# A change to a kernel

A Trainium2 kernel in raw Bass. Each change is traced through the code before it is run; then its result is given, and at the end why.

## The inputs

From the reference program:

~~~python
kernel_name = 'mk_xattn_ffn_d4_seqx_r8_f945d0'
~~~

The reference program's inputs, by name, type and shape:

~~~text
x: float32 [32, 128, 128]
ctx_768: float32 [32, 128, 96]
L0_xattn_Wv: float32 [64, 128]
L0_xattn_bv: float32 [64]
L0_xattn_Wt: float32 [64, 96]
L0_xattn_bt: float32 [64]
L0_ffn_router_w: float32 [8, 128]
L0_ffn_actor_w1: float32 [50, 128]
L0_ffn_actor_b1: float32 [50]
L0_ffn_actor_w2: float32 [6, 50]
L0_ffn_actor_b2: float32 [6]
L0_ffn_gate_w: float32 [8, 336, 128]
L0_ffn_up_w: float32 [8, 336, 128]
L0_ffn_down_w: float32 [8, 128, 336]
L1_xattn_Wq: float32 [128, 128]
L1_xattn_bq: float32 [128]
L1_xattn_Wk: float32 [96, 128]
L1_xattn_bk: float32 [128]
L1_xattn_Wv: float32 [96, 128]
L1_xattn_bv: float32 [128]
L1_ffn_Wr: float32 [128, 8]
L1_ffn_W1: float32 [8, 128, 512]
L1_ffn_W2: float32 [8, 512, 128]
L2_xattn_Wq: float32 [128, 128]
L2_xattn_bq: float32 [128]
L2_xattn_Wk: float32 [96, 128]
L2_xattn_bk: float32 [128]
L2_xattn_Wv: float32 [96, 128]
L2_xattn_bv: float32 [128]
L2_xattn_Wo: float32 [128, 128]
L2_xattn_bo: float32 [128]
L2_ffn_gate_W: float32 [8, 128]
L2_ffn_w1_e: float32 [8, 128, 512]
L2_ffn_w3_e: float32 [8, 128, 512]
L2_ffn_w2_e: float32 [8, 512, 128]
L2_ffn_w1_s: float32 [8, 128, 64]
L2_ffn_w3_s: float32 [8, 128, 64]
L2_ffn_w2_s: float32 [8, 64, 128]
L3_xattn_Wq: float32 [128, 128]
L3_xattn_bq: float32 [128]
L3_xattn_Wk: float32 [128, 96]
L3_xattn_bk: float32 [128]
L3_xattn_Wv: float32 [128, 96]
L3_xattn_bv: float32 [128]
L3_xattn_Wo: float32 [128, 128]
L3_xattn_bo: float32 [128]
L3_ffn_Wr: float32 [128, 8]
L3_ffn_br: float32 [8]
L3_ffn_W1: float32 [8, 128, 256]
L3_ffn_b1: float32 [8, 256]
L3_ffn_W2: float32 [8, 256, 128]
L3_ffn_b2: float32 [8, 128]
~~~

## The kernel

This version passes the check below. Parts that the changes do not touch are left out, as marked.

~~~python
from contextlib import ExitStack
import concourse.bass as bass
from concourse import mybir
ALU = mybir.AluOpType
ACT = mybir.ActivationFunctionType
AX = mybir.AxisListType
F32 = mybir.dt.float32
U32 = mybir.dt.uint32
P = 128
GROUPS = 8
T = 4
N = T * P
# ... lines 13 to 19 left out
LN_EPS, COS_EPS = 1e-5, 1e-8
# ... lines 21 to 34 left out
STEPS = GROUPS // 2
ROUNDS = [(1, 0), (1, 4), (2, 0), (2, 4), (3, 0), (3, 4)]
MAX_TILES = 40
LIST = STEPS * N
# ... lines 39 to 49 left out
ROUTED = [[(L, u, j) for j in range(MAX_TILES)] for u, (L, g0) in enumerate(ROUNDS)]
SHARED = [[(2, None, (g, t)) for g in range(g0, g0 + STEPS) for t in range(T)] for g0 in (0, 4)]
SEGMENTS = [ROUTED[0], ROUTED[1], SHARED[0], ROUTED[2], SHARED[1], ROUTED[3], ROUTED[4], ROUTED[5]]
TILES = [tile for segment in SEGMENTS for tile in segment]
FIRST = [sum(map(len, SEGMENTS[:k])) for k in range(len(SEGMENTS) + 1)]
ROUTED_NO = [sum(u is not None for _, u, _ in TILES[:n]) for n in range(len(TILES) + 1)]
GATED_NO = [sum(L == 2 for L, _, _ in TILES[:n]) for n in range(len(TILES) + 1)]
ROUND_END = [FIRST[k + 1] for k in (0, 1, 3, 5, 6, 7)]
# ... lines 58 to 64 stand in the diff
        self.per = [per] * units if isinstance(per, int) else list(per) + [0] * (units - len(per))
        self.base = [reps * sum(self.per[:L]) for L in range(units)]
    def at(self, layer, g, k):
        return g * self.per[layer] + (self.base[layer] + self.credit + k)
def build(nc, d, out):
    with ExitStack() as ctx:
# ... lines 71 to 74 left out
        def semaphore(name):
# ... lines 76 to 85 left out
        before = const[:, P + 4:P + 68].rearrange("p (e j) -> p e j", j=EXPERTS)
# ... lines 87 to 174 left out
        gate_back = sb("gate_back", [P, 2, T])
# ... lines 176 to 194 left out
        yg = ytmp
# ... lines 196 to 205 left out
        G, U, X = up[0:3]
# ... lines 207 to 223 left out
        proj_read = signal("proj_read", [4, 2, 2, 2])
        kv_read = signal("kv_read", [0, 1, 0, 0])
        kbd_done = signal("kbd_done", [0, 0, 1, 1])
# ... lines 227 to 234 left out
        xnT_done = norm_signals("xnT_done")
        x2T_done = signal("x2T_done", [1, 0, 1, 0])
# ... lines 237 to 251 left out
        aoT_done = signal("aoT_done", [0, 0, T, T])
        wo_done = signal("wo_done", [0, 0, 1, 1])
        bo_done = signal("bo_done", [0, 0, 1, 1])
        resid = signal("resid", 1)
        logits = signal("logits", 1)
        lg_done = signal("lg_done", 1)
# ... lines 258 to 278 left out
        rstep = signal("rstep", [0, 4, 4, 4])
# ... lines 280 to 282 left out
        gathered = [signal(f"gathered{s}", [0, 0, 16 * T, 16 * T, 16 * T]) for s in range(2)]
        cstep = signal("cstep", [0, 0, 1, 1, 1])
        combined = signal("combined", [0, 0, 1, 1, 1], 1)
        zeroed = semaphore("zeroed")
        xsT_psum, xsT_done = semaphore("xsT_psum"), semaphore("xsT_done")
        tile_g, tile_h = semaphore("tile_g"), semaphore("tile_h")
        tile_u, tile_t, tile_w = semaphore("tile_u"), semaphore("tile_t"), semaphore("tile_w")
# ... lines 290 to 295 left out
        def up_bank(L, i, which=0):
# ... lines 297 to 327 left out
        def around(S):
            n, r = divmod(S, PAIRS)
            group = lambda m: CHAIN[m] if 0 <= m < len(CHAIN) else None
            return group(n), group(n - 1), group(n + 1), r
# ... lines 332 to 341 left out
        def round_stored(eng, u):
            for r, stored in enumerate(y_stored):
                eng.wait_ge(stored, 16 * len(range(r, ROUTED_NO[ROUND_END[u]], RING)))
# ... lines 345 to 354 left out
        LN1, LN2 = 0, 1
        block = ctx.enter_context(nc.Block())
        @block.sync
        def _(sp):
# ... lines 359 to 417 left out
            def load_tile(n):
                L, u, j = TILES[n]
# ... lines 420 to 426 left out
            def load_weights(n):
                L, u, j = TILES[n]
# ... lines 429 to 482 left out
        def _(pe):
# ... lines 484 to 487 left out
            def transpose_norm(K, g, w):
                pe.wait_ge(xn_done[w].sem, xn_done[w].at(K, g, 1))
                rows, to = xn2 if K and w == LN2 else xn, D if K < 2 else X
                for t in range(T):
                    mm = pe.transpose(to[:, t * P:(t + 1) * P], rows[:, t, :], ident)
                mm.then_inc(xnT_psum[w].sem, 1)
# ... lines 494 to 507 left out
            def cosine_products(K, g):
                pe.wait_ge(proj_read.sem, proj_read.at(K, g, 4))
# ... lines 510 to 523 left out
            def scores1(g):
                pe.wait_ge(proj_read.sem, proj_read.at(1, g, 2))
# ... lines 526 to 540 left out
            def project_q(K, g):
                pe.wait_ge(xnT_done[LN1].sem, xnT_done[LN1].at(K, g, 1))
                pe.matmul(X[:, :], wq[:, K - 1, :], xnT[:, :], start=True, stop=True).then_inc(proj.sem, 1)
            def project_k(K, g):
                pe.wait_ge(proj_read.sem, proj_read.at(K, g, 1))
                pe.wait_ge(ctx2_loaded[g % 2], 16 * (CHAIN.index((K, g)) // 2 + 1))
                pe.matmul(X[:, :], wk[:, K - 1, :], ctxT2[:, g % 2, :], start=True, stop=True).then_inc(proj.sem, 1)
            def project_v(K, g):
                pe.wait_ge(kbd_done.sem, kbd_done.at(K, g, 1))
# ... lines 550 to 552 left out
            def scores(K, g, r):
                t = r // 2
                if r == 0:
                    pe.wait_ge(proj_read.sem, proj_read.at(K, g, 1))
                    pe.wait_ge(kbd_done.sem, kbd_done.at(K, g, 1))
# ... lines 558 to 564 left out
            def transpose_probs(K, g, r, i):
                q = 2 * r + i
                pe.wait_ge(exp_done.sem, exp_done.at(K, g, q + 1))
                pe.wait_ge(probT_done.sem, probT_done.at(K, g, q))
                for h in range(T):
                    mm = pe.transpose(B4[:, h, :], prob[:, q % 4, h, :], ident)
                mm.then_inc(probT_psum.sem, 1)
            def weigh_values(K, g, r):
                t = r // 2
                if r == 0:
                    pe.wait_ge(proj_read.sem, proj_read.at(K, g, 2))
                pe.wait_ge(probT_done.sem, probT_done.at(K, g, 2 * r + 2))
                if r % 2 == 0:
                    pe.wait_ge(ao_done.sem, ao_done.at(K, g, t))
                for i in range(2):
                    j = 2 * (r % 2) + i
                    cols = slice(32 * j, 32 * j + 32)
                    mm = pe.matmul(D[cols, :], va[:, g % 2, t, cols], probT[:, i, :, :].rearrange("p i q -> p (i q)"),
                                   start=True, stop=True)
                if r % 2:
                    mm.then_inc(av_done.sem, 1)
            def spread_sums(K, g, t):
                pe.wait_ge(rs_wide.sem, rs_wide.at(K, g, t + 1))
                pe.matmul(X[:, 0:P], rwide[:, t % 2, :], ident,
                          start=True, stop=True).then_inc(rs_psum.sem, 1)
            def project_out(K, g):
                pe.wait_ge(aoT_done.sem, aoT_done.at(K, g, T))
                for t in range(T):
                    mm = pe.matmul(X4[:, t, :], aoT[:, t * P:(t + 1) * P], wo[:, K - 2, :], start=True, stop=True)
                mm.then_inc(wo_done.sem, 1)
            def route(K, g):
                pe.wait_ge(xnT_done[LN2].sem, xnT_done[LN2].at(K, g, 1))
                if K == 2:
                    pe.wait_ge(x2T_done.sem, x2T_done.at(K, g, 1))
# ... lines 599 to 603 left out
            def places(K, g):
                pe.wait_ge(mask_done.sem, mask_done.at(K, g, 1))
                pe.sem_inc(alone, 1)
                to = D if K < 2 else X
                pe.matmul(to[:, 0:T * EXPERTS], earlier, mask[:, :, :].rearrange("p t e -> p (t e)"),
                          start=True, stop=True, skip_group_check=True)
                for t in range(T):
                    mm = pe.matmul(to[:, (t + 1) * EXPERTS:(T + 1) * EXPERTS].rearrange("p (u e) -> p u e", e=EXPERTS),
                                   ones[:, :], mask[:, t, :].unsqueeze(1).to_broadcast([P, T - t, EXPERTS]),
                                   start=False, stop=True, skip_group_check=True)
                mm.then_inc(place_psum.sem, 1)
# ... lines 615 to 648 left out
            def up_product(g, i):
                if i == 0:
                    pe.wait_ge(x2T_done.sem, x2T_done.at(0, g, 1))
# ... lines 652 to 676 left out
            def transpose_rows(n):
                r = ROUTED_NO[n]
                if n == 0 or TILES[n - 1][1] != TILES[n][1]:
# ... lines 680 to 685 left out
            def tile_up(n):
                L, u, j = TILES[n]
                w = weights_of(n)
                if u is None:
                    g, t = j
                    if t == 0:
                        pe.wait_ge(x2T_done.sem, x2T_done.at(2, g, 1))
                        pe.wait_ge(shared_loaded, 3 * 16)
                    rows = x2T[:, g % 4, t * P:(t + 1) * P]
                else:
                    r = ROUTED_NO[n]
                    pe.wait_ge(xsT_done, r + 1)
# ... lines 698 to 710 stand in the diff
                    mm.then_inc(tile_u, 1)
            def tile_down(n, turned):
                L, u, j = TILES[n]
                w = weights_of(n)
                pe.wait_ge(tile_h, n + 1)
                if n:
# ... lines 717 to 719 left out
                for c in range(HIDDEN[L] // P):
                    mm = pe.matmul(YT, hT[:, n % 2, c * P:(c + 1) * P],
                                   w[:, DOWN_AT[L] + c * P:DOWN_AT[L] + (c + 1) * P],
                                   start=(c == 0), stop=(c == HIDDEN[L] // P - 1))
                mm.then_inc(tile_y, 1)
            def tile_turns(turns):
                for down, rows, up_ in turns:
                    if down is not None:
                        tile_down(down, ROUTED_NO[down + DEPTH if rows is not None else
                                                  (up_ + 1 if up_ is not None else down + 1)])
                    if rows is not None and TILES[rows][1] is not None:
                        transpose_rows(rows)
                    if up_ is not None:
                        tile_up(up_)
            def step(g):
                if g < STEPS:
# ... lines 736 to 738 left out
                for turns, p in step_slots(g - STEPS):
                    tile_turns(turns)
                    pre(1, g, p)
            def slot(S):
                now, behind, ahead, r = around(S)
                last, _, _, rl = around(S - 1)
                first, second = slot_turns(S)
                if now:
# ... lines 747 to 807 stand in the diff
        @block.scalar
        def _(act):
            act.wait_ge(w_loaded, W0_DMAS)
            for K in (1, 2, 3):
                scale = float(P) ** -0.5 if K == 1 else float(HD) ** -0.5
                ins = act.activation(bqs[:, K - 1:K], bq[:, K - 1:K], ACT.Copy, scale=scale)
            ins.then_inc(started, 1)
            act.wait_ge(started, 2)
            def evacuate_norm(K, g, w):
                act.wait_ge(xnT_psum[w].sem, xnT_psum[w].at(K, g, 1))
                rows, out_ = (D, xnT) if K < 2 else (X, xnT2 if w == LN2 else xnT)
                act.activation(out_[:, :], rows[:, :], ACT.Copy).then_inc(xnT_done[w].sem, 1)
                if w == LN2 and K in (0, 2):
                    act.activation(x2T[:, g % 2 if K == 0 else g % 4, :], rows[:, :], ACT.Copy).then_inc(x2T_done.sem, 1)
            def read_projections(K, g):
                act.wait_ge(proj.sem, proj.at(K, g, 1))
                if K == 0:
                    act.activation(vT, D[0:HID0, :], ACT.Identity, bias=bv0[:, 0:1]).then_inc(proj_read.sem, 1)
                    act.activation(vsq, D[0:HID0, :], ACT.Square, bias=bv0[:, 0:1]).then_inc(proj_read.sem, 1)
                    act.wait_ge(proj.sem, proj.at(K, g, 2))
                    act.activation(tT, A[0:HID0, :], ACT.Copy).then_inc(proj_read.sem, 1)
                    act.activation(tsq, A[0:HID0, :], ACT.Square).then_inc(proj_read.sem, 1)
                    return
                act.activation(qT[:, 0, :], D[:, :], ACT.Identity, bias=bqs[:, K - 1:K], scale=float(P) ** -0.5)\
                    .then_inc(proj_read.sem, 1)
                act.wait_ge(proj.sem, proj.at(K, g, 2))
                act.activation(kT, A[:, :], ACT.Copy).then_inc(proj_read.sem, 1)
            def exponentials1(g):
                act.wait_ge(nmax_done.sem, nmax_done.at(1, g, 1))
                for t in range(T):
                    ins = act.activation(prob[:, 0, t, :], A4[:, t, :], ACT.Exp, bias=nmax[:, 0, t:t + 1],
                                         accum_out=sums[:, 0, t:t + 1])
                ins.then_inc(exp_done.sem, 1)
            def read_queries(K, g):
                act.wait_ge(proj.sem, proj.at(K, g, 1))
                act.activation(qT[:, g % 2, :], X[:, :], ACT.Identity, bias=bqs[:, K - 1:K], scale=float(HD) ** -0.5)\
                    .then_inc(proj_read.sem, 1)
            def spread_keys(K, g):
                act.wait_ge(proj.sem, proj.at(K, g, 2))
                for i in range(4):
                    ins = act.activation(kbd[:, g % 2, i, :], X[:, :], ACT.Copy, scale=head_mask[:, i:i + 1])
                ins.then_inc(kbd_done.sem, 1)
            def read_values(K, g):
                act.wait_ge(proj.sem, proj.at(K, g, 3))
                act.activation(va[:, g % 2, :, :], X4[:, :, :], ACT.Copy).then_inc(proj_read.sem, 1)
            def exponentials(K, g, r, i):
                q = 2 * r + i
                t, j = q // 4, q % 4
                act.wait_ge(nmax_done.sem, nmax_done.at(K, g, q + 1))
                for h in range(T):
                    ins = act.activation(prob[:, q % 4, h, :], scores_in[i][:, h, :], ACT.Exp, bias=nmax[:, i, h:h + 1],
                                         accum_out=sums[:, t % 2, T * j + h:T * j + h + 1])
                ins.then_inc(exp_done.sem, 1)
            def evacuate_probs(K, g, r, i):
                act.wait_ge(probT_psum.sem, probT_psum.at(K, g, 2 * r + i + 1))
                act.activation(probT[:, i, :, :], B4[:, :, :], ACT.Copy).then_inc(probT_done.sem, 1)
            def exp_logits(K, g):
                act.wait_ge(dl_done.sem, dl_done.at(K, g, 1))
                act.activation(ex[:, :, :], dl[:, :, :], ACT.Exp).then_inc(ex_done.sem, 1)
# ... lines 867 to 900 left out
            def tile_hidden(n):
                L = TILES[n][0]
                act.wait_ge(tile_g, n + 1)
                if L == 3:
                    for c in range(HIDDEN[L] // P):
                        ins = act.activation(hT[:, n % 2, c * P:(c + 1) * P], up_of(n)[:, c * P:(c + 1) * P], ACT.Relu,
                                             bias=weights_of(n)[:, B1_AT + c:B1_AT + c + 1])
                    ins.then_inc(tile_h, 1)
                elif L == 2:
                    act.activation(tg[:, n % 2, :], G[:, :], ACT.Tanh, scale=0.5).then_inc(tile_t, 1)
                else:
                    act.activation(hT[:, n % 2, :], up_of(n)[:, :], ACT.Relu).then_inc(tile_h, 1)
            def tile_turns(turns):
                for _, _, up_ in turns:
                    if up_ is not None:
                        tile_hidden(up_)
            def step(g):
                if g < STEPS:
                    for p in range(PRE_LEN[1]):
                        pre(1, g, p)
                    return
                for turns, p in step_slots(g - STEPS):
                    pre(1, g, p)
                    tile_turns(turns)
            def slot(S):
# ... lines 926 to 953 stand in the diff
        @block.vector
        def _(dve):
            dve.memset(ctxT2[C:C + 1, :, :], 1.0).then_inc(started, 1)
            dve.wait_ge(started, 2)
            dve.wait_ge(w_loaded, W0_DMAS)
# ... lines 959 to 961 left out
            def norm_moments(K, g, w):
                if w == LN1 and K == 1:
                    dve.wait_ge(x_added.sem, x_added.at(0, g, EXPERTS))
                if w == LN1 and K > 1:
                    dve.wait_ge(combined.sem, combined.at(K, g, 1))
                if w == LN2:
                    dve.wait_ge(resid.sem, resid.at(K, g, 1))
                dve.wait_ge(mom_done[w].sem, mom_done[w].at(K, g, 0))
                dve.sem_inc(alone, 1)
                for t in range(T):
                    ins = dve.bn_stats(stats[:, w, t, :], x[:, g, t, :])
                ins.then_inc(stats_done[w].sem, 1)
                dve.wait_ge(stats_done[w].sem, stats_done[w].at(K, g, 1))
                dve.sem_inc(alone, 1)
                for t in range(T):
                    ins = dve.bn_aggr(moments[:, w, t, :], stats[:, w, t, :])
                ins.then_inc(mom_done[w].sem, 1)
            def normalize(K, g, w):
                dve.wait_ge(rstd_done[w].sem, rstd_done[w].at(K, g, 1))
                rows = xn2 if K and w == LN2 else xn
                if K and w == LN2 and (K, g) != (1, 0):
                    dve.wait_ge(scattered.sem, scattered.at(K, g, 0))
                for t in range(T):
                    ins = dve.tensor_scalar(rows[:, t, :], x[:, g, t, :], moments[:, w, t, 0:1], rstd[:, w, t:t + 1],
                                            ALU.subtract, ALU.mult)
                ins.then_inc(xn_done[w].sem, 1)
            def cosine(K, g, p):
# ... lines 989 to 991 left out
                if p == 6:
                    dve.wait_ge(cos_psum.sem, cos_psum.at(K, g, 3))
                    for t in range(T):
                        ins = dve.tensor_scalar(rden[:, t, :], D4[:, t, :], norm[:, t:t + 1], 1.0 / COS_EPS,
                                                ALU.mult, ALU.min)
                    ins.then_inc(cos_dve.sem, 1)
                    dve.wait_ge(cos_dve.sem, cos_dve.at(K, g, 1))
                    dve.tensor_tensor(tmp[:, :, :], A4[:, :, :], rden, ALU.mult).then_inc(cos_dve.sem, 1)
                    dve.wait_ge(cos_dve.sem, cos_dve.at(K, g, 2))
                    dve.tensor_tensor(x[:, g, :, :], x[:, g, :, :], tmp[:, :, :], ALU.add).then_inc(resid.sem, 1)
# ... lines 1002 to 1014 left out
            def invert_sums(K, g, t):
                dve.wait_ge(exp_done.sem, exp_done.at(K, g, 4 * t + 4))
                dve.reciprocal(rsum[:, t % 2, :], sums[:, t % 2, :]).then_inc(rsum_done.sem, 1)
                dve.wait_ge(rsum_done.sem, rsum_done.at(K, g, t + 1))
                dve.tensor_copy(rwide[:, t % 2, :].rearrange("p (h d) -> p h d", d=HD),
                                rsum[:, t % 2, :].unsqueeze(2).to_broadcast([P, HEADS, HD])).then_inc(rs_wide.sem, 1)
            def pick_heads(K, g, t):
                dve.wait_ge(av_done.sem, av_done.at(K, g, t + 1))
                dve.tensor_tensor(ao[:, :, :], D4[:, :, :], head_mask.unsqueeze(2).to_broadcast([P, 4, P]),
                                  ALU.mult).then_inc(ao_done.sem, 1)
# ... lines 1025 to 1030 stand in the diff
            def add_attention(K, g):
                dve.wait_ge(wo_done.sem, wo_done.at(K, g, 1))
                dve.wait_ge(bo_done.sem, bo_done.at(K, g, 1))
                dve.tensor_tensor(x[:, g, :, :], x[:, g, :, :], X4[:, :, :], ALU.add).then_inc(resid.sem, 1)
            def add_attention1(K, g):
                dve.wait_ge(av_done.sem, av_done.at(K, g, 1))
                dve.reciprocal(rsum[:, 0, 0:T], sums[:, 0, 0:T]).then_inc(rsum_done.sem, 1)
                dve.wait_ge(rsum_done.sem, rsum_done.at(K, g, 1))
                dve.tensor_tensor(tmp[:, :, :], D4[:, :, :], rsum[:, 0, 0:T].unsqueeze(2).to_broadcast([P, T, P]),
                                  ALU.mult).then_inc(ao_done.sem, 1)
                dve.wait_ge(ao_done.sem, ao_done.at(K, g, 1))
                dve.tensor_tensor(x[:, g, :, :], x[:, g, :, :], tmp[:, :, :], ALU.add).then_inc(resid.sem, 1)
            def gate_start(K, g):
                dve.wait_ge(logits.sem, logits.at(K, g, 1))
                lgp = (B if K < 2 else X)[:, 0:T * EXPERTS].rearrange("p (t e) -> p t e", t=T)
                if K == 3:
                    dve.tensor_tensor(lg[:, :, :], lgp, br3[:, :].unsqueeze(1).to_broadcast([P, T, EXPERTS]),
                                      ALU.add).then_inc(lg_done.sem, 1)
                else:
                    dve.tensor_copy(lg[:, :, :], lgp).then_inc(lg_done.sem, 1)
                dve.wait_ge(lg_done.sem, lg_done.at(K, g, 1))
# ... lines 1052 to 1060 left out
            def find_k(K, g):
# ... lines 1062 to 1064 left out
                dve.scalar_tensor_tensor(out=al[:, :, :], in0=alp, scalar=0.5,
                                         in1=ab2[:, :].unsqueeze(1).to_broadcast(wide),
                                         op0=ALU.mult, op1=ALU.add).then_inc(gstep.sem, 1)
# ... lines 1068 to 1075 left out
                dve.scalar_tensor_tensor(out=al[:, :, :], in0=aeq[:, :, :], scalar=-64.0,
                                         in1=iota1.unsqueeze(1).to_broadcast(wide),
                                         op0=ALU.mult, op1=ALU.add).then_inc(gstep.sem, 1)
# ... lines 1079 to 1081 left out
                dve.scalar_tensor_tensor(out=wsel[:, :, :], in0=rank[:, :, :], scalar=-64.0,
                                         in1=kk[:, :].unsqueeze(2).to_broadcast([P, T, EXPERTS]),
                                         op0=ALU.add, op1=ALU.is_lt).then_inc(gstep.sem, 1)
            def gate_finish(K, g):
# ... lines 1086 to 1088 left out
                if K == 0:
                    dve.wait_ge(ex_done.sem, ex_done.at(K, g, 1))
                    dve.tensor_tensor(wsel[:, :, :], wsel[:, :, :], ex[:, :, :], ALU.mult).then_inc(gstep.sem, 1)
                else:
                    dve.wait_ge(ex_done.sem, ex_done.at(K, g, 1))
                    dve.scalar_tensor_tensor(out=wsel[:, :, :], in0=rank[:, :, :], scalar=2.0, in1=ex[:, :, :],
                                             op0=ALU.is_lt, op1=ALU.mult).then_inc(gstep.sem, 1)
# ... lines 1096 to 1101 left out
                dve.scalar_tensor_tensor(out=gstat[:, :, :] if K else gates[:, g % 2, :, :],
                                         in0=wsel[:, :, :], scalar=GATE_SCALE[K],
                                         in1=grec[:, :].unsqueeze(2).to_broadcast(wide),
                                         op0=ALU.mult, op1=ALU.mult).then_inc(gates_done.sem, 1)
            def rank_sum(K, g):
                dve.wait_ge(rank_pool.sem, rank_pool.at(K, g, 2))
                dve.tensor_reduce(rank[:, :, :].rearrange("p t e -> p (t e)"),
                                  gt[:, :, :, :].rearrange("p t e j -> p (t e) j"), AX.X, ALU.add)\
# ... lines 1110 to 1113 left out
            def find_rows(K, g):
                dve.wait_ge(place_psum.sem, place_psum.at(K, g, 1))
                wide, rows = [P, T, EXPERTS], D if K < 2 else X
                dve.tensor_tensor(place[:, :, :], rows[:, 0:T * EXPERTS].rearrange("p (t e) -> p t e", t=T),
                                  next_row[:, :].unsqueeze(1).to_broadcast(wide), ALU.add).then_inc(rstep.sem, 1)
                dve.wait_ge(rstep.sem, rstep.at(K, g, 1))
                dve.tensor_tensor(next_row[:, :], next_row[:, :], rows[:, T * EXPERTS:(T + 1) * EXPERTS], ALU.add)\
                    .then_inc(rstep.sem, 1)
                dve.wait_ge(gates_done.sem, gates_done.at(K, g, 1))
                for s in range(2):
                    dve.scalar_tensor_tensor(out=pick[:, s, :, :], in0=rank[:, :, :], scalar=float(s),
                                             in1=place[:, :, :], op0=ALU.is_equal, op1=ALU.mult)
                    ins = dve.scalar_tensor_tensor(out=pick[:, 2 + s, :, :], in0=rank[:, :, :], scalar=float(s),
                                                   in1=gstat[:, :, :], op0=ALU.is_equal, op1=ALU.mult)
                ins.then_inc(rstep.sem, 1)
                dve.wait_ge(rstep.sem, rstep.at(K, g, 3))
                dve.tensor_reduce(picked[:, :, :].rearrange("p s t -> p (s t)"),
                                  pick[:, :, :, :].rearrange("p s t e -> p (s t) e"), AX.X, ALU.add)\
                    .then_inc(rstep.sem, 1)
                dve.wait_ge(rstep.sem, rstep.at(K, g, 4))
                dve.tensor_copy(routes[:, g, :, :], picked[:, :, :])
                dve.tensor_copy(pos_now[:, :, :], picked[:, 0:2, :]).then_inc(pos_done.sem, 1)
            def recall(K, g):
# ... lines 1137 to 1152 stand in the diff
                    norm_moments(K, g, LN1)
                if p == 1:
                    normalize(K, g, LN1)
                if K == 0:
                    cosine(K, g, p)
                else:
# ... lines 1159 to 1165 left out
                if p == n:
                    norm_moments(K, g, LN2)
                if p == n + 1:
                    normalize(K, g, LN2)
                if p == n + 3:
                    gate_start(K, g)
                if p == n + 4:
                    rank_sum(K, g)
                    if K == 0:
                        dve.wait_ge(act_pool.sem, act_pool.at(K, g, 1))
                        dve.tensor_scalar(ay2, ay2, GELU_C, 1.0, ALU.mult, ALU.add).then_inc(act_dve.sem, 1)
                if K == 0 and p == n + 5:
                    dve.wait_ge(act1.sem, act1.at(K, g, 2))
                    dve.scalar_tensor_tensor(out=aa, in0=ath, scalar=1.0, in1=ay, op0=ALU.add, op1=ALU.mult)\
# ... lines 1180 to 1214 left out
            def make_table(u):
# ... lines 1216 to 1219 left out
                dve.wait_ge(pos_done.sem, pos_done.at(ROUNDS[u][0], ROUNDS[u][1] + STEPS - 1, 1))
# ... lines 1221 to 1225 left out
                dve.tensor_reduce(ntile[:, :], tcmp, AX.X, ALU.add).then_inc(tstep.sem, 1)
                after(3)
                dve.tensor_tensor(ncmp, ntile[:, :].unsqueeze(1).to_broadcast([P, EXPERTS, EXPERTS]),
                                  before, ALU.mult).then_inc(tstep.sem, 1)
                after(4)
                dve.tensor_reduce(tprev[:, :], ncmp, AX.X, ALU.add).then_inc(tstep.sem, 1)
                after(5)
                dve.tensor_tensor(tend[:, :], tprev[:, :], ntile[:, :], ALU.add).then_inc(tstep.sem, 1)
# ... lines 1234 to 1237 left out
                dve.tensor_tensor(jcmp2, jcmp, ntile[:, :].unsqueeze(1).to_broadcast(per_tile),
                                  ALU.mult).then_inc(tstep.sem, 1)
                after(8)
                dve.tensor_reduce(tile_e[:, :], jcmp, AX.X, ALU.add)
                dve.tensor_reduce(tile_o[:, :], jcmp2, AX.X, ALU.add).then_inc(tstep.sem, 1)
# ... lines 1243 to 1245 left out
                dve.scalar_tensor_tensor(out=tile_r[:, :], in0=tile_e[:, :], scalar=float(LIST // P),
                                         in1=tile_k[:, :], op0=ALU.mult, op1=ALU.add).then_inc(tstep.sem, 1)
# ... lines 1248 to 1252 left out
            def tile_result(n):
                L, u, j = TILES[n]
# ... lines 1255 to 1269 left out
            def tile_gated(n):
                k = GATED_NO[n] + 1
                dve.wait_ge(tile_t, k)
                dve.scalar_tensor_tensor(out=tg[:, n % 2, :], in0=tg[:, n % 2, :], scalar=1.0, in1=G[:, :],
                                         op0=ALU.add, op1=ALU.mult).then_inc(tile_w, 1)
                dve.wait_ge(tile_w, k)
                dve.wait_ge(tile_u, k)
                dve.tensor_tensor(hT[:, n % 2, :], tg[:, n % 2, :], U[:, :], ALU.mult).then_inc(tile_h, 1)
            def tile_turns(turns):
                for down, rows, up_ in turns:
                    if rows is not None and TILES[rows][1] is not None:
                        r = ROUTED_NO[rows]
                        dve.wait_ge(xsT_psum, r + 1)
                        dve.tensor_copy(xsT[:, r % 2, :], XT).then_inc(xsT_done, 1)
                    if down is not None:
                        tile_result(down)
                    if up_ is not None and TILES[up_][0] == 2:
                        tile_gated(up_)
            def step(g):
                if g == STEPS:
                    make_table(0)
                if g < STEPS:
                    for p in range(PRE_LEN[1]):
                        pre(1, g, p)
                    return
                for turns, p in step_slots(g - STEPS):
                    tile_turns(turns)
                    pre(1, g, p)
            def slot(S):
                now, behind, ahead, r = around(S)
# ... lines 1300 to 1338 stand in the diff
                        make_table(ROUNDS.index((K, g - STEPS + 1)))
            def end():
                turns = turns_of(7)
# ... lines 1342 to 1348 stand in the diff
            pool.memset(ones[:, :], 1.0)
            pool.memset(half[:, 0:8], -0.5)
            pool.memset(half[:, 8:16], 0.5)
            pool.memset(eps[:, :], LN_EPS).then_inc(consts, 1)
            pool.memset(gt[:, :, :, :], 0.0).then_inc(consts, 1)
            pool.memset(zeros, 0.0).then_inc(consts, 1)
# ... lines 1355 to 1358 left out
            def inverse_deviation(K, g, w):
                pool.wait_ge(mom_done[w].sem, mom_done[w].at(K, g, 1))
                pool.tensor_tensor(vare[:, w, :], moments[:, w, :, 1], eps[:, :], ALU.add).then_inc(vare_done[w].sem, 1)
                pool.wait_ge(vare_done[w].sem, vare_done[w].at(K, g, 1))
                pool.tensor_tensor(rstd[:, w, :], vare[:, w, :], half[:, 0:T], ALU.pow).then_inc(rstd_done[w].sem, 1)
            def norms(K, g):
# ... lines 1365 to 1367 left out
                pool.tensor_tensor(diag, ident.unsqueeze(1).to_broadcast([P, T, P]),
                                   norm[:, T:2 * T].unsqueeze(2).to_broadcast([P, T, P]), ALU.mult)\
                    .then_inc(norm_pool.sem, 1)
            def count_before(K, g):
                full = [P, T, EXPERTS, EXPERTS]
                pool.wait_ge(compared.sem, compared.at(K, g, 1))
                pool.tensor_tensor(eq[:, :, :, :], eq[:, :, :, :], before.unsqueeze(1).to_broadcast(full),
                                   ALU.mult).then_inc(rank_pool.sem, 1)
# ... lines 1376 to 1387 left out
            def gather(K, g):
                pool.wait_ge(recalled.sem, recalled.at(K, g, 1))
                pool.sem_inc(alone, 1)
                for s in range(2):
                    for t in range(T):
                        pool.indirect_dma_start(
                            out=yg[:, s, t, :], in_=list_from(K, g)[:, :], out_offset=None,
                            in_offset=bass.IndirectOffsetOnAxis(ap=pos_back[:, s, t:t + 1], axis=0))\
                            .then_inc(gathered[s].sem, 16)
            def pre(K, g, p):
# ... lines 1398 to 1406 left out
                if K == 0 and p == n + 4:
                    pool.wait_ge(act1.sem, act1.at(K, g, 1))
                    pool.tensor_tensor(ay2, ay, ay, ALU.mult).then_inc(act_pool.sem, 1)
                    pool.wait_ge(act_dve.sem, act_dve.at(K, g, 1))
                    pool.tensor_tensor(ay2, ay2, ay, ALU.mult).then_inc(act_pool.sem, 1)
            def add_bias(K, g):
                pool.wait_ge(xn_done[LN1].sem, xn_done[LN1].at(K, g, 1))
# ... lines 1414 to 1417 left out
            def hidden(g, i):
# ... lines 1419 to 1422 left out
                pool.tensor_tensor(hid[0:rows, i % HRING, :], tg[0:rows, i % 2, :], uc[0:rows, i % 2, :],
                                   ALU.mult).then_inc(hid_ready.sem, 1)
            def add_expert(g, e):
# ... lines 1426 to 1428 left out
                pool.tensor_tensor(x[:, g, :, :], x[:, g, :, :], ytmp[:, e % 2, :, :], ALU.add)\
# ... lines 1430 to 1444 left out
                        add_expert(g, done_before(0, i))
                add_expert(g, EXPERTS - 1)
            def step(g):
                for p in range(PRE_LEN[1]):
                    pre(1, g, p)
                    if p == NORM2[1] + 7:
# ... lines 1451 to 1467 stand in the diff
            def end():
                for g in range(GROUPS):
                    if g % STEPS == 0:
                        round_stored(pool, 4 + g // STEPS)
                    gather(4, g)
# ... lines 1473 to 1480 left out
    before = np.broadcast_to(np.tril(np.ones((EXPERTS, EXPERTS), np.float32), -1).reshape(1, 64), (P, 64))
# ... lines 1482 to 1528 left out
~~~

## The check

Each version is built for the chip and then run in the instruction-level simulator with its race detector on. The run must end, and the outputs must be finite and agree with the reference within bounds. A version can fail by a data race, a semaphore race, a deadlock, NaN or inf, wrong values, a read of memory that it has not written, or a refusal by the build. The simulator fills memory that was never written with NaN and refuses most reads of bytes that still belong to an earlier tile. The race detector takes semaphore waits and drains, with what follows from them, as order. Queue order serves between TensorE's matmuls and transposes, except in the row-tile case below; on another engine it does not order a compute instruction's write after an earlier compute instruction's read, whatever the distance. It also counts as data races, when nothing orders them, two engines on one PSUM bank and 32-partition quadrant, reads included; two matmuls from different row tiles of one tiling mode into one bank and quadrant; and two Pool instructions in which different Q7 cores both read or both write the same 16 partitions, the cores being counted from each operand's start partition. A wait on an engine's compute instruction covers its earlier compute instructions. Most reads of SBUF or PSUM bytes last written under another tensor's name are refused, padding included.

## Change 1, to the kernel above

~~~diff
--- before.py
+++ after.py
@@ -58,7 +58,7 @@
 PAIRS = QUADS // 2
 CHAIN = [(K, g) for K in (2, 3) for g in range(GROUPS)]
 SPAN = {1: (-6, 24), 2: (24, 42), 3: (42, 56), 4: (57, 74), 5: (74, 88), 6: (105, 136)}
-SLOTS = range(-9, PAIRS * len(CHAIN) + PAIRS)
+SLOTS = range(-10, PAIRS * len(CHAIN) + PAIRS)
 class Signal:
     def __init__(self, sem, per, credit=0, units=LAYERS + 1, reps=GROUPS):
         self.sem, self.credit = sem, credit
@@ -698,13 +698,16 @@
                     pe.wait_ge(wt_loaded[r % WRING], 16 * (r // WRING + 1))
                     rows = xsT[:, r % 2, :]
                 both = L == 2 or n and TILES[n - 1][0] == 2
-                if n > (not both):
+                if L == 2 and TILES[n - 1][0] == 2:
+                    pe.wait_ge(tile_w, GATED_NO[n])
+                elif n > (not both):
                     pe.wait_ge(tile_h, n if both else n - 1)
                 bank_g = up_of(n)
                 for c in range(HIDDEN[L] // P):
                     mm = pe.matmul(bank_g[:, c * P:(c + 1) * P], w[:, c * P:(c + 1) * P], rows, start=True, stop=True)
                 mm.then_inc(tile_g, 1)
                 if L == 2:
+                    pe.wait_ge(tile_h, n)
                     for c in range(HIDDEN[L] // P):
                         mm = pe.matmul(U[:, c * P:(c + 1) * P], w[:, HIDDEN[L] + c * P:HIDDEN[L] + (c + 1) * P], rows,
                                        start=True, stop=True)
@@ -747,61 +750,68 @@
                     scores(*now, r)
                 if last:
                     transpose_probs(*last, rl, 0)
+                if r == 1 and last:
+                    spread_sums(*last, 3)
+                if r == 3 and now:
+                    if behind:
+                        pe.wait_ge(resid.sem, resid.at(*behind, 1))
+                    spread_sums(*now, 0)
+                if r == 4 and behind:
+                    if ahead:
+                        pe.wait_ge(xnT_done[LN1].sem, xnT_done[LN1].at(*ahead, 1))
+                    elif now:
+                        pe.wait_ge(aoT_done.sem, aoT_done.at(*now, 1))
+                    transpose_norm(*behind, LN2)
+                if r == 6 and behind:
+                    if ahead:
+                        pe.wait_ge(kbd_done.sem, kbd_done.at(*ahead, 1))
+                    elif now:
+                        pe.wait_ge(aoT_done.sem, aoT_done.at(*now, 2))
+                    places(*behind)
+                tile_turns(first)
+                if last:
+                    transpose_probs(*last, rl, 1)
+                if r == 4 and ahead:
+                    if behind:
+                        pe.wait_ge(xnT_done[LN2].sem, xnT_done[LN2].at(*behind, 1))
+                        if behind[0] == 2:
+                            pe.wait_ge(x2T_done.sem, x2T_done.at(*behind, 1))
+                    elif now:
+                        pe.wait_ge(aoT_done.sem, aoT_done.at(*now, 1))
+                    project_q(*ahead)
+                if r == 5 and now:
+                    if behind:
+                        pe.wait_ge(lg_done.sem, lg_done.at(*behind, 1))
+                    elif ahead:
+                        pe.wait_ge(proj_read.sem, proj_read.at(*ahead, 1))
+                    spread_sums(*now, 1)
+                if r == 7 and now:
+                    if ahead:
+                        pe.wait_ge(proj_read.sem, proj_read.at(*ahead, 2))
+                    elif behind:
+                        pe.wait_ge(rstep.sem, rstep.at(*behind, 2))
+                    spread_sums(*now, 2)
+                tile_turns(second)
+                if last:
+                    weigh_values(*last, rl)
+                if r == 1 and behind:
+                    project_out(*behind)
                 if r == 3 and ahead:
                     if now:
                         pe.wait_ge(aoT_done.sem, aoT_done.at(*now, 1))
                     transpose_norm(*ahead, LN1)
                 if r == 4 and behind:
+                    if ahead:
+                        pe.wait_ge(proj_read.sem, proj_read.at(*ahead, 1))
                     route(*behind)
                 if r == 5 and ahead:
                     if now:
                         pe.wait_ge(aoT_done.sem, aoT_done.at(*now, 2))
                     project_k(*ahead)
-                tile_turns(first)
-                if last:
-                    transpose_probs(*last, rl, 1)
-                if r == 1 and behind:
-                    project_out(*behind)
-                if r == 3 and behind:
-                    if ahead:
-                        pe.wait_ge(xnT_done[LN1].sem, xnT_done[LN1].at(*ahead, 1))
-                    elif now:
-                        pe.wait_ge(aoT_done.sem, aoT_done.at(*now, 1))
-                    transpose_norm(*behind, LN2)
-                if r == 4 and ahead:
-                    if behind:
-                        pe.wait_ge(lg_done.sem, lg_done.at(*behind, 1))
-                    project_q(*ahead)
-                if r == 5 and behind:
-                    if ahead:
-                        pe.wait_ge(kbd_done.sem, kbd_done.at(*ahead, 1))
-                    elif now:
-                        pe.wait_ge(aoT_done.sem, aoT_done.at(*now, 2))
-                    places(*behind)
                 if r == 6 and ahead:
                     if behind:
                         pe.wait_ge(rstep.sem, rstep.at(*behind, 2))
                     project_v(*ahead)
-                tile_turns(second)
-                if last:
-                    weigh_values(*last, rl)
-                if last and rl % 2:
-                    t = rl // 2
-                    if r == 2 and behind:
-                        pe.wait_ge(resid.sem, resid.at(*behind, 1))
-                    if r == 4:
-                        if ahead:
-                            pe.wait_ge(proj_read.sem, proj_read.at(*ahead, 1))
-                        elif behind:
-                            pe.wait_ge(lg_done.sem, lg_done.at(*behind, 1))
-                    if r == 6:
-                        if ahead:
-                            pe.wait_ge(proj_read.sem, proj_read.at(*ahead, 2))
-                        elif behind:
-                            pe.wait_ge(rstep.sem, rstep.at(*behind, 2))
-                    if r == 0:
-                        pe.wait_ge(aoT_done.sem, aoT_done.at(*last, 3))
-                    spread_sums(*last, t)
             def end():
                 tile_turns(turns_of(7))
             run(lambda: first_group(pe, pre), trip, step, slot, end, pe)
@@ -926,28 +936,31 @@
                 now, behind, ahead, r = around(S)
                 last, _, _, rl = around(S - 1)
                 first, second = slot_turns(S)
+                if r == 0 and around(S - 1)[2]:
+                    read_values(*around(S - 1)[2])
+                if r == 6 and ahead:
+                    spread_keys(*ahead)
                 if last:
                     evacuate_probs(*last, rl, 0)
                 if now:
                     exponentials(*now, r, 0)
+                if not first and last:
+                    evacuate_probs(*last, rl, 1)
+                if r == 4 and behind:
+                    evacuate_norm(*behind, LN2)
+                tile_turns(first[:1])
+                if now:
+                    exponentials(*now, r, 1)
+                tile_turns(first[1:])
+                if first and last:
+                    evacuate_probs(*last, rl, 1)
+                if r == 4 and ahead:
+                    read_queries(*ahead)
+                tile_turns(second)
+                if r == 5 and behind:
+                    exp_logits(*behind)
                 if r == 3 and ahead:
                     evacuate_norm(*ahead, LN1)
-                if r == 5 and ahead:
-                    spread_keys(*ahead)
-                if now:
-                    exponentials(*now, r, 1)
-                tile_turns(first)
-                if last:
-                    evacuate_probs(*last, rl, 1)
-                if r == 3 and behind:
-                    evacuate_norm(*behind, LN2)
-                if r == 4 and ahead:
-                    read_queries(*ahead)
-                if r == 4 and behind:
-                    exp_logits(*behind)
-                if r == 6 and ahead:
-                    read_values(*ahead)
-                tile_turns(second)
             def end():
                 tile_turns(turns_of(7))
             run(lambda: first_group(act, pre), trip, step, slot, end, act)
@@ -1025,6 +1038,7 @@
                 dve.wait_ge(ao_done.sem, ao_done.at(K, g, t + 1))
                 dve.tensor_reduce(ao_sum[:, :], ao[:, :, :].rearrange("p i q -> p q i"), AX.X, ALU.add)\
                     .then_inc(ao_summed.sem, 1)
+            def divide_heads(K, g, t):
                 dve.wait_ge(ao_summed.sem, ao_summed.at(K, g, t + 1))
                 dve.wait_ge(rs_psum.sem, rs_psum.at(K, g, t + 1))
                 dve.tensor_tensor(aoT[:, t * P:(t + 1) * P], ao_sum[:, :], X[:, 0:P], ALU.mult).then_inc(aoT_done.sem, 1)
@@ -1137,16 +1151,15 @@
                 dve.wait_ge(combined.sem, combined.at(K, g, 0))
                 dve.tensor_copy(gate_back[:, :, :], routes[:, g, 2:4, :])
                 dve.tensor_copy(pos_back[:, :, :], routes[:, g, 0:2, :]).then_inc(recalled.sem, 1)
-            def combine(K, g):
-                for s in range(2):
-                    dve.wait_ge(gathered[s].sem, gathered[s].at(K, g, 16 * T))
-                    if s:
-                        dve.wait_ge(cstep.sem, cstep.at(K, g, 1))
-                    for t in range(T):
-                        ins = dve.scalar_tensor_tensor(out=x[:, g, t, :], in0=yg[:, s, t, :],
-                                                       scalar=gate_back[:, s, t:t + 1], in1=x[:, g, t, :],
-                                                       op0=ALU.mult, op1=ALU.add)
-                    ins.then_inc((combined if s else cstep).sem, 1)
+            def combine(K, g, s):
+                dve.wait_ge(gathered[s].sem, gathered[s].at(K, g, 16 * T))
+                if s:
+                    dve.wait_ge(cstep.sem, cstep.at(K, g, 1))
+                for t in range(T):
+                    ins = dve.scalar_tensor_tensor(out=x[:, g, t, :], in0=yg[:, s, t, :],
+                                                   scalar=gate_back[:, s, t:t + 1], in1=x[:, g, t, :],
+                                                   op0=ALU.mult, op1=ALU.add)
+                ins.then_inc((combined if s else cstep).sem, 1)
             def pre(K, g, p):
                 n = NORM2[K]
                 if p == 0:
@@ -1300,39 +1313,43 @@
                 last, _, _, rl = around(S - 1)
                 before_last, _, _, rb = around(S - 2)
                 first, second = slot_turns(S)
-                if before_last and rb % 2:
-                    pick_heads(*before_last, rb // 2)
-                if last and rl % 2:
-                    invert_sums(*last, rl // 2)
-                if r == 3 and behind:
-                    normalize(*behind, LN2)
-                if r == 6 and behind:
-                    find_rows(*behind)
                 if now:
                     score_max(*now, r, 0)
                     score_max(*now, r, 1)
+                if last and rl % 2:
+                    invert_sums(*last, rl // 2)
+                if r == 5 and behind:
+                    gate_start(*behind)
+                if before_last and rb % 2:
+                    pick_heads(*before_last, rb // 2)
+                tile_turns(first)
+                if before_last and rb % 2:
+                    divide_heads(*before_last, rb // 2)
+                if r == 1 and ahead:
+                    combine(*ahead, 0)
+                if r == 2 and ahead:
+                    norm_moments(*ahead, LN1)
+                if r == 3 and ahead:
+                    normalize(*ahead, LN1)
+                if r == 6 and behind:
+                    find_rows(*behind)
+                tile_turns(second)
+                if r == 1 and ahead:
+                    combine(*ahead, 1)
+                if r == 2 and behind:
+                    add_attention(*behind)
+                    norm_moments(*behind, LN2)
+                if r == 3 and behind:
+                    normalize(*behind, LN2)
                 if r == 5 and behind:
                     rank_sum(*behind)
-                tile_turns(first)
-                if r == 1 and behind:
-                    add_attention(*behind)
-                if r == 2 and behind:
-                    norm_moments(*behind, LN2)
-                if r == 2 and ahead:
-                    combine(*ahead)
-                    norm_moments(*ahead, LN1)
-                if r == 4 and behind:
-                    gate_start(*behind)
-                if r == 5 and behind:
                     gate_finish(*behind)
-                tile_turns(second)
-                if r == 2 and ahead:
-                    normalize(*ahead, LN1)
-                if r == 7:
+                if r == 6:
                     later = around(S + 2 * PAIRS)[0]
                     if later:
                         recall(*later)
-                    if S == SLOTS[0]:
+                if r == 7:
+                    if S == SLOTS[1]:
                         make_table(1)
                     elif around(S - PAIRS)[0] and around(S - PAIRS)[0][1] % STEPS == STEPS - 1:
                         K, g = around(S - PAIRS)[0]
@@ -1342,7 +1359,8 @@
                 for g in range(GROUPS):
                     tile_turns(turns[11 * g:11 * (g + 1)])
                     recall(4, g)
-                    combine(4, g)
+                    combine(4, g, 0)
+                    combine(4, g, 1)
             run(lambda: first_group(dve, pre), trip, step, slot, end, dve)
         @block.gpsimd
         def _(pool):
@@ -1451,17 +1469,18 @@
                         scatter(1, g)
             def slot(S):
                 now, behind, ahead, r = around(S)
-                if r == 0 and ahead:
-                    if ahead[1] % STEPS == 0:
-                        round_stored(pool, 2 * (ahead[0] - 2) + ahead[1] // STEPS)
-                    gather(*ahead)
+                coming = around(S + PAIRS)[2]
+                if r == 7 and coming:
+                    if coming[1] % STEPS == 0:
+                        round_stored(pool, 2 * (coming[0] - 2) + coming[1] // STEPS)
+                    gather(*coming)
+                if r == 2 and ahead:
+                    inverse_deviation(*ahead, LN1)
                 if r == 2 and behind:
                     inverse_deviation(*behind, LN2)
-                if r == 2 and ahead:
-                    inverse_deviation(*ahead, LN1)
-                if r == 4 and behind:
+                if r == 5 and behind:
                     count_before(*behind)
-                if r == 4 and ahead:
+                if r == 5 and ahead:
                     add_bias(*ahead)
                 if r == 6 and behind:
                     scatter(*behind)
~~~

### Trace

1. Hunks in order.
 - `SLOTS` starts at -10 instead of -9.
 - PE `tile_up`: for a gated tile after a gated tile, the wait before bank G becomes `tile_w`; a `tile_h` wait is added before bank U.
 - PE `slot`: the order of the bank X users and some of their waits change, and `spread_sums` is named by r.
 - ACT `slot`: evacuations move, `read_values` moves from r 6 to r 0 through `around(S - 1)[2]`, and `first` is split.
 - DVE: `divide_heads` is split off and `combine` takes s. The `slot` order changes, `recall` goes to r 6, `make_table(1)` to `SLOTS[1]`.
 - DVE `end`: two `combine` calls.
 - Pool `slot`: `gather` goes to r 7 of the earlier group; `count_before` and `add_bias` go to r 5.

2. `SLOTS`. S=-10 gives divmod(-10, 8) = (-2, 6), with now, behind and ahead None. `around(6)[0]` is CHAIN[0], so `recall(2,0)` runs there. S=-9 is r 7: `make_table(1)` runs as before, and `coming = around(-1)[2]` is CHAIN[0], whose gather waits for `recalled`. Later, `recall` of chain group m falls in n=m-2, r 6, and `combine` of m-1 falls in n=m-2, r 1, so `combined.at(K, g, 0)` is already produced. The gather follows through `recalled`, which also covers reuse of `yg`. Closed.

3. `tile_up`. Can G be overwritten while tile n-1 is still using it? `tile_w >= GATED_NO[n]` means the DVE product that reads G for n-1 is complete, and that product waited on `tile_t`, after ACT's Tanh read. `tg[:, n % 2]` was last read by tile n-2's final product, earlier on DVE; a wait on an engine's compute instruction covers its earlier compute instructions. U is guarded by `pe.wait_ge(tile_h, n)`. When the previous tile is not gated, the `elif` waits for `tile_h` n. Closed.

4. X in slots 3 and 4. `spread_sums(now, 0)` waits for `resid` of behind, produced at the end of DVE slot 2. At r 4, `transpose_norm(*behind, LN2)` waits for `xnT_done[LN1]` of ahead, which ACT produces at the end of slot 3, after PE's transpose at its own slot 3 end. `project_q` waits for behind's LN2 evacuation and `x2T_done`; ACT does both before `first[:1]`. `route` waits for `proj_read` 1, from `read_queries` before ACT's `second`. No loop here.

5. X in slots 5 and 6. `spread_sums(now, 1)` waits for `lg_done`; DVE's `gate_start` is ahead of `first` in slot 5, and its `logits` come from the end of PE slot 4. `project_k` is at the end of slot 5 and ACT's `spread_keys` opens slot 6. `places` waits for that `kbd_done` before `first`. DVE `find_rows` follows `first`, and `project_v`, at the end of PE slot 6, waits for `rstep` 2. Closed.

6. X in slot 7. PE runs, in order:
`tile_turns(first)`, `transpose_probs(*last, rl, 1)`, then
`pe.wait_ge(proj_read.sem, proj_read.at(*ahead, 2))`, `spread_sums(*now, 2)`, and only then `tile_turns(second)`.
`proj_read` has 2 increments per group for K=2 and 3: `read_queries` gives the first, `read_values` the second. So this wait needs `read_values(*ahead)`.

7. Where is that call on ACT? `if r == 0 and around(S - 1)[2]: read_values(...)`. For PE at S=79 (n=9, r 7), ahead is CHAIN[10]. ACT reads its values at S=80, since `around(79)[2]` is CHAIN[10]. ACT reaches S=80 only after all of S=79, including `tile_turns(second)`. There `tile_hidden(up_)` begins with `act.wait_ge(tile_g, n + 1)`, incremented by PE's `tile_up` in `second`, behind the wait in step 6.

8. Can the queue be released another way? ACT executes in order, `read_values` exists nowhere else for this group, and `tile_g` is raised only by `tile_up`. The loop is: PE waits for `proj_read` 2; ACT must first finish `tile_hidden` of S=79's `second`; that needs `tile_g`; PE issues it after its wait. DVE's `divide_heads` at r 7 also waits for `rs_psum`, and so stalls too.

9. Does `second` hold an up turn in an r 7 slot? The body of `slot_turns` is left out. A slot with r 7, now and ahead occurs, among others, at S = 7, 15, 23 in `SPAN[1]`, then at S=31, 39, 47, 55, and at S=79 and 87 in `SPAN[5] = (74, 88)`. The latter span has 14 slots for the 40 tiles of `ROUTED[3]`, almost three a slot. An empty `second` at every r 7 would need a special rule, and none is printed. If `second` were empty there, ACT would move on and the wait would be met.

10. Comparison with the removed lines: `read_values` stood in slot 6 before ACT's `second`, and the PE wait stood after PE's `second`, so no tile turn lay inside the dependency. Both sides have now moved, and `read_values` in the wrong direction relative to the PE wait.

11. Remaining places. `combine(*ahead, 0)` and `combine(*ahead, 1)` are chained by `cstep`. The earlier `round_stored` meets `SPAN[1]` ending at 24, with gather at S=23 and combine at S=25; the tail of the turns is left out, so nothing is concluded. `divide_heads` uses `ao_sum` in the same slot as `pick_heads`, behind `ao_summed`. Pool's `count_before` at r 5 waits on `compared`; DVE's `rank_sum` is after `second`. No certain fault.

12. Forecast: the X hand-over in slot 7 closes a cycle between PE and ACT as soon as an r 7 slot has an up turn in `second`, on every schedule. No data fault found comes earlier. A stop by deadlock is expected; the remaining doubt is the hidden split of turns.

Verdict before the run: it deadlocks (chance of passing: 12 in 100).

### Result

The version deadlocked.

~~~text
DeadlockException: Deadlock detected!
simulate(): machine quiescent with 24 timeline(s) still parked — deadlock:
  core 0 I-14869: parked on SemWait { wait: SyncWait { sync_type: semaphore, id: 142, ant_name: Some("rs_wide"), wait_mode: sem_ge_imm, wait_value: Some(4), wait_reg: None }, receive_overhead_ns: 29 }
  core 0 I-23375: parked on SemWait { wait: SyncWait { sync_type: semaphore, id: 187, ant_name: Some("tile_g"), wait_mode: sem_ge_imm, wait_value: Some(51), wait_reg: None }, receive_overhead_ns: 8 }
[cut]
~~~

## Trying a fix

The cut message shows `rs_wide` >= 4 and `tile_g` >= 51. The latter is ACT's `tile_hidden(50)`, likely held by a stalled PE. The former fits `spread_sums(2, 0, 3)`. At S=1, `last` is around(0)[0], CHAIN[0], so the added `spread_sums(*last, 3)` wants its fourth sum now. DVE makes that in `invert_sums(*last, 3)` at S=8, after exponentials that need PE's later scores: a cycle. At r 1 the finished group is `behind`; a repair must name it, since DVE divides its t=3 in that slot. Steps 6 to 9 found another misplaced hand-over, likely to show next: PE needs `read_values(*ahead)` in slot 7, but ACT makes it in slot 0. It belongs at the head of ACT's slot 7, after `project_v` in slot 6.

~~~diff
--- before.py
+++ after.py
@@ -751,6 +751,6 @@
                 if last:
                     transpose_probs(*last, rl, 0)
-                if r == 1 and last:
-                    spread_sums(*last, 3)
+                if r == 1 and behind:
+                    spread_sums(*behind, 3)
                 if r == 3 and now:
                     if behind:
@@ -937,6 +937,6 @@
                 last, _, _, rl = around(S - 1)
                 first, second = slot_turns(S)
-                if r == 0 and around(S - 1)[2]:
-                    read_values(*around(S - 1)[2])
+                if r == 7 and ahead:
+                    read_values(*ahead)
                 if r == 6 and ahead:
                     spread_keys(*ahead)
~~~

At S=9 `spread_sums(*behind, 3)` finds the sums inverted at S=8; its `rs_wide` wait also covers DVE's earlier read of bank X for t=2. `read_values` now needs only PE's slot 6, so PE's wait in slot 7 can end before `second`. Neither edit changes a count. The remaining risk lies in the left-out turns, SP's slots and hidden semaphore orders, since the run stopped early and much of the new schedule is untested. Chance of passing: 77 in 100.

The patched version passed the check.

The pass confirms that the `behind` edit cures the shown deadlock; the patched version was not run on a chip. The count 4 as the fourth sum rests on the left-out `rs_wide` declaration, and the second hand-over on the left-out `slot_turns`; no run tested the `read_values` edit alone. It does not hold back ACT's slot 7 evacuations: the transposes that they wait for follow `project_v` in PE's queue anyway.

## Why change 1 failed

The deciding rule is in the code: a queue cannot pass a wait whose increment depends on its own later instructions. The removed code kept to it by calling `spread_sums(*last, t)` for t=3 at r 0, where `last` is still the finished group. A chip would hang too; the Trainium skill's page on debugging hangs lists unsatisfiable waits as a cause.

The trace in hindsight. The trace forecast the deadlock from another cause than the one that stopped the run: it never tested `spread_sums` for t=3, and PE stops in slot 1, before any slot 7 of a current group.

Step 11's "No certain fault" is false: `spread_sums(*last, 3)` at S=1 blocks on every schedule. Step 12's "the remaining doubt is the hidden split of turns" is false too: the stop at S=1 comes whatever that split is.

The `proj_read` cycle of steps 6 to 9 rests on the left-out `slot_turns`; the runs neither show nor refute it. The patched version does not have it: `read_values` opens ACT's slot 7, so PE's wait there no longer depends on ACT's `second` of that slot.

To carry over. When a call moves to another slot of a software pipeline, evaluate its group name (`last`, `behind`, `now`) at the new r, and check in which slot the awaited count is produced for that group.
